# A change to a kernel

A Trainium2 kernel in raw Bass. Each change is traced through the code before it is run; then its result is given, and at the end why.

## The inputs

The reference program's inputs, by name, type and shape:

~~~text
L0_attn_h: float32 [2, 1024, 256]
L0_attn_Wq_c: float32 [256, 64]
L0_attn_Wq_up: float32 [64, 2048]
L0_attn_Wk: float32 [256, 128]
L0_attn_Wv: float32 [256, 128]
L0_attn_W_comp: float32 [4096, 128]
L0_attn_q_norm_w: float32 [128]
L0_attn_k_norm_w: float32 [128]
L0_attn_sink: float32 [16]
L0_attn_Wg: float32 [4, 512, 256]
L0_attn_Wo: float32 [1024, 256]
L0_ffn_weight: float32 [256, 256]
L0_ffn_bias: float32 [256]
~~~

## The kernel

This version passes the check below. Parts that the changes do not touch are left out, as marked.

~~~python
from contextlib import ExitStack
import concourse.bass as bass
import numpy as np
from concourse import mybir
BATCH, SEQ, HID = 2, 1024, 256
HEADS, D, QC = 16, 128, 64
BLK, WIN = 16, 64
ROPE = 64
GROUPS, INTER = 4, 256
# ... lines 10 to 16 stand in the diff
PAIRS = HEADS // 2
KC = HID // P
VW = D + 1
SPAN = WIN + SEQ
SCALE = float(D) ** -0.5
# ... lines 22 to 39 left out
def build(nc, h, wqc, wqup, wk, wv, wcomp, qnw, knw, sink, wg, wo, fw, fb, rope_t, block_t, window_t, out):
    f32, bf16, i32 = mybir.dt.float32, mybir.dt.bfloat16, mybir.dt.int32
    f32r, f16 = mybir.dt.float32r, mybir.dt.float16
    ALU, ACT, AX = mybir.AluOpType, mybir.ActivationFunctionType, mybir.AxisListType
    h_v = h.rearrange("b (j p) c -> p (b j) c", p=P)
    out_v = out.rearrange("b s c -> (b s) c")
    ctx = ExitStack()
    with ctx:
        def sb(name, shape, dt=f32):
            return ctx.enter_context(nc.sbuf_tensor(name, shape, dt))
        def sem(name):
            return ctx.enter_context(nc.semaphore(name))
        H = sb("H", [P, NT, HID])
        ident = sb("ident", [P, P])
        rope_s = sb("rope_s", [P, TPB, TAB])
        level = sb("level", [P, P], bf16)
        keep = sb("keep", [P, HEADS, WIN])
        wqup_p = sb("wqup_p", [P, 2, HEADS * D], f32r)
        xcT = sb("xcT", [P, NT * P], f32r)
# ... lines 59 to 66 stand in the diff
        sinkb = sb("sinkb", [P, HEADS])
        e0, e1w, skp, skm = (sb(n, [P, HEADS]) for n in ("e0", "e1w", "skp", "skm"))
        e1 = sb("e1", [P, PAIRS])
        qw, kw, wqk = (sb(n, [P, 1]) for n in ("qw", "kw", "wqk"))
        room_h, room_comp, room_wg = (sb(n, [P, w]) for n, w in (
            ("room_h", KC * BATCH * SEQ), ("room_comp", BLK * KC * D), ("room_wg", HEADS * INTER)))
        with nc.sbuf_tensor("room_wgT", [P, KC * HEADS * P], f32) as room_wgT:
# ... lines 74 to 80 stand in the diff
        wgT = room_wgT[:, :].rearrange("p (k f) -> p k f", k=KC)
# ... lines 82 to 87 stand in the diff
        sq = part(room_wg, 0, "p (a d) -> p a d", d=D)
        sqk = part(room_wgT, 0, "p (a d) -> p a d", d=D)
        rt1 = part(room_comp, 2048, "p (a d) -> p a d", HEADS * ROPE, d=ROPE)
        rt2 = part(room_comp, 3072, "p (a d) -> p a d", HEADS * ROPE, d=ROPE)
        wqup_s, rest = (CW[:, TPB * n:TPB * (n + 1), :].rearrange("p a n -> p (a n)") for n in range(2))
        fw_s = part(rest, 0, "p (k n) -> p k n", KC * HID, k=KC)
        wk_s, wv_s = (part(rest, 512 + 256 * n, "p (k n) -> p k n", KC * D, k=KC) for n in range(2))
        wqc_s = part(rest, 1024, "p (k n) -> p k n", KC * QC, k=KC)
        ckr, ones = rest[:, 1152:1280], rest[:, 1280:1408]
# ... lines 97 to 100 left out
        ao = part(room_wg, 2048, "p (c a d) -> p c a d", c=2, d=D)
# ... lines 102 to 107 left out
        y, z, x1, res = (room_wo[:, HID * n:HID * (n + 1)] for n in range(4))
        PcT = part(room_wo, 1024, "p (a q) -> p a q", TPB * P, q=P)
# ... lines 110 to 116 left out
        PS = ctx.enter_context(nc.psum_tensor("PS", [P, 8 * 512], f32))
        def bank(b, n=1):
            return PS[:, 512 * b:512 * (b + n)]
        s_h = [sem(f"s_h{g}") for g in range(4)]
        s_tab, s_blk, s_comp, s_wg, s_wo, s_wk, s_wqc, s_wv, s_wq, s_small = (sem(n) for n in (
            "s_tab", "s_blk", "s_comp", "s_wg", "s_wo", "s_wk", "s_wqc", "s_wv", "s_wq", "s_small"))
        s_id = sem("s_id")
        s_ps = sem("s_ps")
        s_eva, s_evd = sem("s_eva"), sem("s_evd")
        s_hi, s_lo = sem("s_hi"), sem("s_lo")
        s_wh, s_wl = sem("s_wh"), sem("s_wl")
# ... lines 128 to 145 stand in the diff
        def ffn_bank(mid):
            return bank(7) if mid else bank(6)
        def wait(eng, s, value):
            if value > 0:
                eng.wait_ge(s, value)
        def groups(t):
            return t % TPB + 1
        def scores(t):
# ... lines 154 to 163 stand in the diff
            return [g for g in range(n) if by_scalar[start + g] != bool(mine)]
        def two(g):
            return gbank(g).rearrange("p (k n) -> p k n", k=2)
        def four(g):
            return gbank(g).rearrange("p (t d) -> p t d", d=D)
# ... lines 169 to 175 left out
        def values(eng, copy, signal, g):
            eng.wait_ge(s_ps, G_V + g + 1)
            t, v = 4 * g, four(G_V + g)
            w = V[:, :, 0:D].rearrange("p (t c) d -> p c t d", c=2)
            n = 3 if g % 2 else 4
            copy(w[:, 1, t:t + 4, :], v)
            copy(w[64:P, 0, t:t + 4, :], v[0:64, :, :])
            copy(w[0:64, 0, t + 1:t + 1 + n, :], v[64:P, 0:n, :]).then_inc(signal, 1)
        def value_weights(eng, copy, mine):
            for g in ours(mine, G_CW, 8):
                eng.wait_ge(s_ps, G_CW + g + 1)
                copy(staged[:, 2 * g:2 * g + 2, :], two(G_CW + g)).then_inc(s_cwd if mine else s_cwa, 1)
        def copied(eng, g):
            if g < 0:
                return
            for first, n, at in ((G_XC, 4, 1), (G_KT, 5, 5)):
                if first <= g < first + n:
                    eng.wait_ge(s_lo, at + g - first + 1)
                    return
            if G_WE <= g < G_CW:
                eng.wait_ge(s_wl, g - G_WE + 1)
                return
            if G_CW <= g < G_FT:
                eng.wait_ge(s_cwa if by_scalar[g] else s_cwd,
                            sum(by_scalar[x] == by_scalar[g] for x in range(G_CW, g + 1)))
                return
            before = [x for x in range(g + 1) if not (G_WE <= x < G_FT or G_XC <= x < G_XC + 4 or G_KT <= x < G_KT + 5)]
            eng.wait_ge(s_eva if by_scalar[g] else s_evd, sum(by_scalar[x] == by_scalar[g] for x in before))
        PARTS = ((0, 0), (1, 0), (0, 1))
# ... lines 205 to 209 left out
        def _(sp):
            for g in range(4):
                sp.dma_start(H[:, 4 * g:4 * g + 4, :], h_v[:, 4 * g:4 * g + 4, :]).then_inc(s_h[g], 16)
            sp.dma_start(wcomp_s[:, :, :], wcomp.rearrange("(m p) d -> p m d", p=P)).then_inc(s_comp, 16)
            sp.dma_start(rope_s[:, :, :], rope_t).then_inc(s_tab, 16)
            sp.dma_start(wg_s[:, :, :], wg.rearrange("g (f p) i -> p (g f) i", p=P)).then_inc(s_wg, 16)
            sp.dma_start(wo_s[:, :, :], wo.rearrange("(k p) n -> p k n", p=P)).then_inc(s_wo, 16)
            sp.dma_start(window, window_t).then_inc(s_tab, 16)
            def queries(t):
                wait(sp, p_cs, t)
                for n, hf, ready in ((0, 0, a_qt), (0, 1, a_qt), (1, 0, d_ql), (1, 1, d_ql)):
                    heads = slice(8 * hf, 8 * hf + 8)
# ... lines 222 to 227 stand in the diff
                    sp.wait_ge(s_cwd, 3)
                    sp.dma_start(cw_rows, staged.rearrange("p h c -> p (h c)")).then_inc(s_cww, 16)
                if i + 1 < NT:
                    queries(i + 1)
# ... lines 232 to 240 stand in the diff
            made = [0]
            def begin(g):
                assert g == made[0]
                if g < G_WE:
                    copied(pe, g - 8)
                return gbank(g)
            def end(ins):
                ins.then_inc(s_ps, 1)
                made[0] += 1
# ... lines 250 to 303 left out
            end(nc.tensor.transpose(b[:, 0:P], K[:, NT, :], ident[:, :]))
            pe.wait_ge(s_wg, 16)
            for g in range(8):
                b = begin(G_WG + g)
                for k in range(KC):
                    for f in range(2):
# ... lines 310 to 315 stand in the diff
                pe.wait_ge(s_wo, 16)
                for g in range(8):
                    copied(pe, G_WG + g)
                    if g >= 4:
                        copied(pe, G_WE + g - 4)
                    b = begin(G_WE + g)
                    for f in range(2):
                        hd = 2 * g + f
# ... lines 324 to 335 left out
            def value_weights():
                pe.wait_ge(s_setd, 1)
                for g in range(8):
                    copied(pe, G_WE + g)
                    copied(pe, G_CW + g - 4)
                    b = begin(G_CW + g)
                    for f in range(2):
                        for n, (kp, wp) in enumerate(PARTS):
                            last = nc.tensor.matmul(b[:, f * HID:(f + 1) * HID], ckTv[:, kp, :], Weff[:, wp, 2 * g + f, :],
                                                    start=n == 0, stop=n == 2)
                    end(last)
            def step(i, front, mid, proj, ffn):
                if front:
                    t = i + 1
# ... lines 350 to 356 stand in the diff
                                                        wqup_p[:, w, n * 512:(n + 1) * 512], start=w == 0, stop=w == 1)
                        last.then_inc(p_q, 1)
                if ffn:
                    pe.wait_ge(g_x1, i - 1)
                    wait(pe, d_fr, i - 2)
                    for k in range(KC):
                        last = nc.tensor.transpose(ffn_bank(mid)[:, HID + k * P:HID + (k + 1) * P],
                                                   x1[:, k * P:(k + 1) * P], ident[:, :])
                    last.then_inc(p_xt, 1)
                def feed_forward():
                    pe.wait_ge(a_xt, i - 1)
                    for k in range(KC):
                        last = nc.tensor.matmul(ffn_bank(mid)[:, HID:2 * HID], x1T[:, k, :], wfT[:, k, :],
                                                start=k == 0, stop=k == KC - 1)
                    last.then_inc(p_f, 1)
                if ffn and not mid:
                    feed_forward()
                if i == 0:
                    pe.wait_ge(s_lo, 10)
                    copied(pe, G_CW + 6)
                    copied(pe, G_CW + 7)
                    pe.wait_ge(s_sets, 1)
                    pe.wait_ge(s_setd, 2)
                if mid:
# ... lines 381 to 387 stand in the diff
                                                    qT[:, qp, 8 * hf:8 * hf + 8, c * WIN:(c + 1) * WIN],
                                                    start=n == 0, stop=n == 2)
                        last.then_inc(p_sw, 1)
                        if ffn and u == 1:
                            feed_forward()
                    first, n = (i // TPB) * NBLK, SUB * groups(i)
                    for hf in range(2):
                        pe.wait_ge(a_tanh, 4 * i + 2 + hf)
# ... lines 396 to 402 left out
                    last.then_inc(p_cs, 1)
# ... lines 404 to 408 left out
                def project_blocks(start, chunks):
                    if 0 in chunks:
                        pe.wait_ge(a_ct, t + 1)
                        if t == 0:
                            pe.wait_ge(s_cwr, 16)
                    end, last = groups(t) - 1, None
# ... lines 415 to 419 left out
                if proj:
                    t = i - 1
                    if i == 1:
                        copied(pe, G_FT)
                    wait(pe, d_y, t)
                    if ffn and mid:
# ... lines 426 to 444 stand in the diff
                        pe.wait_ge(a_tanh, 4 * i + 4)
                    else:
                        pe.wait_ge(d_ao, 2 * i + 1)
                    for pr in (3, 4, 5, 0, 1, 2, 6, 7):
                        if c == 0 and pr in (0, 6):
                            pe.wait_ge(a_ec, 2 * i + 1 + pr // 6)
                        pv = bank((4, 6, 5)[pr // 3])[:, (pr % 3) * VW:(pr % 3 + 1) * VW]
                        last = nc.tensor.matmul(pv, Pm[:, c, 2 * pr:2 * pr + 2, :], V[:, 2 * i + c, :],
                                                start=True, stop=True)
                    last.then_inc(p_pv, 1)
                if mid:
                    values(0)
# ... lines 457 to 488 stand in the diff
            act.dma_start(wk_s[:, :, :], wk.rearrange("(k p) n -> p k n", p=P)).then_inc(s_wk, 16)
            act.dma_start(wqc_s[:, :, :], wqc.rearrange("(k p) n -> p k n", p=P)).then_inc(s_wqc, 16)
            for r in range(2):
# ... lines 492 to 495 left out
            act.dma_start(kw[:, :], knw.rearrange("(p a) -> p a", a=1)).then_inc(s_small, 16)
# ... lines 497 to 499 left out
            def narrow(dst, src, s):
                nc.scalar.activation(dst, src, ACT.Copy).then_inc(s, 1)
            def evac(g, dst, src, scale=1.0):
                act.wait_ge(s_ps, g + 1)
                nc.scalar.mul(dst, src, scale).then_inc(s_eva, 1)
# ... lines 505 to 510 left out
            nc.scalar.activation(wqup_p[:, 0, :], wqup_s[:, :], ACT.Copy).then_inc(s_hi, 1)
            copied(act, G_K + 2)
            copied(act, G_K + 3)
            nc.scalar.activation(sqk, K[:, 0:NT, :], ACT.Square).then_inc(s_sq, 1)
# ... lines 515 to 518 left out
            for g in range(4):
                act.wait_ge(s_ps, G_XC + g + 1)
                nc.scalar.activation(xcT[0:QC, g * 512:(g + 1) * 512], gbank(G_XC + g)[0:QC, :],
                                     ACT.Copy).then_inc(s_hi, 1)
            act.wait_ge(s_blk, 16)
            nc.scalar.activation(level[:, :], tables[:, 0:P], ACT.Copy).then_inc(s_sets, 1)
# ... lines 525 to 529 left out
            act.wait_ge(s_ps, G_V + 4)
            nc.scalar.activation(below, tables[:, P:].unsqueeze(1).to_broadcast([P, HEADS, NBLK]),
                                 ACT.Copy).then_inc(s_sets, 1)
            if by_scalar[G_FS]:
                evac(G_FS, fscale[:, :], gbank(G_FS)[:, 0:1], 1.0 / (HID * HID))
            for g in range(5):
                act.wait_ge(s_ps, G_KT + g + 1)
                if g == 4:
                    act.wait_ge(s_setd, 1)
                nc.scalar.mul(*key_parts(g)[:2], wqk[:, 0:1]).then_inc(s_hi, 1)
            for g in ours(0, G_WG, 8):
                evac(G_WG + g, wgT[:, :, 2 * g * P:2 * g * P + 256], two(G_WG + g))
# ... lines 542 to 548 stand in the diff
                        act.wait_ge(p_q, 2 * i + 3 + hf)
                        wait(act, d_red, 2 * i + 2)
                        wait(act, p_pv, 2 * i)
                        nc.scalar.activation(sq[:, 8 * hf:8 * hf + 8, :],
                                             qbank(hf).rearrange("p (a d) -> p a d", d=D),
                                             ACT.Square).then_inc(a_sq, 1)
                if ffn:
                    act.wait_ge(p_xt, i - 1)
# ... lines 557 to 559 left out
                if mid:
                    for u, b in enumerate((6, 4, 5, 6)):
                        c, hf = divmod(u, 2)
                        if hf == 0:
                            wait(act, g_mask, 2 * i + c - 1)
                        act.wait_ge(p_sw, 4 * i + u + 1)
                        nc.scalar.activation(E[:, c, 8 * hf:8 * hf + 8, :], bank(b).rearrange("p (a q) -> p a q", q=WIN),
                                             ACT.Tanh, scale=1.0 / CAP).then_inc(a_tanh, 1)
                    for c in range(2):
                        act.wait_ge(a_tanh, 4 * i + 2 * c + 2)
                        nc.scalar.activation(E[:, c, :, :], E[:, c, :, :], ACT.Exp, scale=CAP).then_inc(a_es, 1)
                if mid:
                    if i == 0:
                        evac(G_FT, wfT[:, :, :], two(G_FT))
                    act.wait_ge(d_cmax, i + 1)
                    wait(act, p_ct, i)
                    n = SUB * groups(i)
                    for hd in range(HEADS):
                        last = nc.scalar.activation(Ec[:, 0:n, hd], bank(4 + hd // 8)[:, (hd % 8) * n:(hd % 8 + 1) * n], ACT.Exp,
                                                    bias=mn[:, hd:hd + 1], accum_out=sc[:, hd:hd + 1])
                        if hd % 8 == 7:
                            last.then_inc(a_ec, 1)
                if front:
                    for hf in range(2):
                        act.wait_ge(d_qn, 2 * i + 3 + hf)
# ... lines 585 to 602 stand in the diff
            V_ = nc.vector
            since = [0]
            def link(ins):
                ins.then_inc(s_chain, 1)
                since[0] += 1
                dve.wait_ge(s_chain, since[0])
# ... lines 609 to 637 left out
            def evac(g, dst, src, scale=None):
                dve.wait_ge(s_ps, g + 1)
                if scale is None:
                    V_.tensor_copy(dst, src).then_inc(s_evd, 1)
                else:
                    V_.tensor_scalar(dst, src, scale, None, ALU.mult).then_inc(s_evd, 1)
            V_.memset(ones[:, :], 1.0).then_inc(s_id, 1)
# ... lines 645 to 658 left out
            V_.tensor_tensor(wqup_p[:, 1, :], wqup_s[:, :], wqup_p[:, 0, :].bitcast(f32), ALU.subtract).then_inc(s_lo, 1)
# ... lines 660 to 666 left out
            V_.tensor_tensor(K[:, :, :], K[:, :, :], ny[:, 0:NT + 1].unsqueeze(2).to_broadcast([P, NT + 1, D]),
                             ALU.mult).then_inc(s_ks, 1)
# ... lines 669 to 674 left out
            for g in range(4):
                dve.wait_ge(s_hi, g + 2)
                V_.tensor_tensor(xcT[QC:P, g * 512:(g + 1) * 512], gbank(G_XC + g)[0:QC, :],
                                 xcT[0:QC, g * 512:(g + 1) * 512].bitcast(f32), ALU.subtract).then_inc(s_lo, 1)
            dve.wait_ge(s_kr, 1)
            V_.tensor_tensor(K[:, 0:NT, 0:ROPE], rt1[:, :, :], rt2[:, :, :], ALU.add).then_inc(s_kn, 1)
            dve.wait_ge(s_small, 80)
            V_.tensor_reduce(fsum[:, :], fw_s[:, :, :], AX.XY, ALU.add, apply_absolute_value=True).then_inc(s_fs, 1)
            link(V_.scalar_tensor_tensor(wqk[:, :], qw[:, :], SPREAD ** -0.5, kw[:, :], ALU.mult, ALU.mult))
            link(V_.tensor_scalar(skm[:, :], sinkb[:, :], 0.0, None, ALU.max))
            V_.tensor_tensor(skp[:, :], sinkb[:, :], skm[:, :], ALU.subtract).then_inc(s_sm, 1)
            for g in ours(1, G_V, 4):
                values(dve, V_.tensor_copy, s_evd, g)
            if not by_scalar[G_FS]:
                evac(G_FS, fscale[:, :], gbank(G_FS)[:, 0:1], 1.0 / (HID * HID))
            for g in range(4):
                dve.wait_ge(s_hi, 6 + g)
                hi, src, lo = key_parts(g)
                V_.scalar_tensor_tensor(lo, src, wqk[:, 0:1], hi, ALU.mult, ALU.subtract).then_inc(s_lo, 1)
# ... lines 694 to 700 stand in the diff
            for g in ours(1, G_WG, 8):
                evac(G_WG + g, wgT[:, :, 2 * g * P:2 * g * P + 256], two(G_WG + g))
            copied(dve, G_FS)
            link(V_.tensor_scalar(fthr[:, :], fscale[:, :], 1e-10, 0.5, ALU.add, ALU.mult))
            link(V_.tensor_scalar(fthn[:, :], fthr[:, :], -1.0, None, ALU.mult))
            V_.tensor_scalar(fw_a[:, :, :], fw_s[:, :, :], fthr[:, 0:1], fscale[:, 0:1], ALU.is_gt, ALU.mult)
            link(V_.tensor_scalar(fw_b[:, :, :], fw_s[:, :, :], fthn[:, 0:1], fscale[:, 0:1], ALU.is_lt, ALU.mult))
            V_.tensor_tensor(wfT[:, :, :], fw_a[:, :, :], fw_b[:, :, :], ALU.subtract).then_inc(s_fw, 1)
            dve.wait_ge(s_e, 2)
# ... lines 710 to 715 stand in the diff
                row = slice(32 * n + 32, 32 * n + 33)
                if n:
                    link(V_.tensor_copy(skh[:, n - 1, :], left[:, :]))
                    link(V_.tensor_tensor(skr[:, n - 1, :], left[:, :], skh[:, n - 1, :], ALU.subtract))
                    left = skr[:, n - 1, :]
                V_.tensor_copy(below[row, :, NBLK - 1], left[row, :])
            V_.memset(ny[:, :], 1.0).then_inc(s_out, 16)
            V_.memset(nu[:, :], -0.5).then_inc(s_setd, 1)
            link(V_.memset(nx[:, :], 1.0))
# ... lines 725 to 732 stand in the diff
                t = i + 1
                if front:
                    for hf in range(2):
                        dve.wait_ge(a_sq, 2 * t + hf + 1)
                        V_.tensor_reduce(ssq[:, 8 * hf:8 * hf + 8], sq[:, 8 * hf:8 * hf + 8, :], AX.X, ALU.add).then_inc(d_red, 1)
                    dve.wait_ge(d_red, 2 * t + 2)
                    V_.tensor_scalar(nx[:, 0:HEADS], ssq[:, :], SPREAD / D, SPREAD * 1e-6, ALU.mult, ALU.add).then_inc(d_nq, 1)
                if ffn:
                    dve.wait_ge(p_f, i - 1)
                    dve.wait_ge(g_xb, i - 1)
                    wait(dve, g_out, i - 2)
                    V_.tensor_tensor(z[:, :], ffn_bank(mid)[:, HID:2 * HID], x1b, ALU.add).then_inc(d_fr, 1)
                    dve.wait_ge(d_fr, i - 1)
                    chained(V_.bn_stats(bns[:, 1, :], z[:, :]))
                tab = rope_s[:, t % TPB:t % TPB + 1, :]
                def rope_products(hf):
                    heads = slice(8 * hf, 8 * hf + 8)
                    q_rope = by_head(hf)[:, :, 0:ROPE]
                    V_.tensor_tensor(rt2[:, heads, :], q_rope, tab[:, :, ROPE:].to_broadcast([P, 8, ROPE]), ALU.mult)
                    V_.tensor_tensor(q_rope, q_rope, tab[:, :, 0:ROPE].to_broadcast([P, 8, ROPE]), ALU.mult).then_inc(d_rope, 1)
# ... lines 753 to 756 left out
                if mid:
                    dve.wait_ge(p_cs, i + 1)
                    wait(dve, a_ec, 2 * i)
                    V_.tensor_reduce(mn[:, :].rearrange("p (b a) -> p b a", b=2), scores(i), AX.X, ALU.max,
                                     negate=True).then_inc(d_cmax, 1)
# ... lines 762 to 765 left out
                if front:
                    for hf in range(2):
                        heads = slice(8 * hf, 8 * hf + 8)
                        dve.wait_ge(d_rope, 2 * t + hf + 1)
                        for half in range(2):
                            dst, src = (slice(32 * x, 32 * x + 32) for x in (half, 1 - half))
                            last = V_.tensor_tensor(by_head(hf)[:, :, dst], by_head(hf)[:, :, dst], rt2[:, heads, src], ALU.add)
                        last.then_inc(d_add, 1)
                if front:
                    dve.wait_ge(g_rs, t + 1)
                    for hf in range(2):
                        heads = slice(8 * hf, 8 * hf + 8)
                        dve.wait_ge(d_add, 2 * t + hf + 1)
                        V_.tensor_tensor(by_head(hf), by_head(hf),
                                         ny[:, heads].unsqueeze(2).to_broadcast([P, 8, D]), ALU.mult).then_inc(d_qn, 1)
                if first:
                    weights_rest(5, 6, 7)
                def divide(c):
                    dve.wait_ge(p_pv, 2 * i + c + 1)
# ... lines 785 to 788 left out
                    for pv, d, e in zip((full[:, :, :, D], third[:, :, D]), split(dn), split(e1)):
                        chained(V_.tensor_tensor(d, pv, e, ALU.add))
                    if c == 0:
                        dve.wait_ge(a_ec, 2 * i + 2)
                        wait(dve, g_cn, i)
# ... lines 794 to 810 stand in the diff
                    wait(dve, s_qt, 64 * i + 48 + 16 * hf)
                    V_.tensor_tensor(qp[:, 1, heads, :], by_head(hf), qp[:, 0, heads, :], ALU.subtract).then_inc(d_ql, 1)
                if mid:
                    divide(0)
                if front:
                    query_rest(0)
                    query_rest(1)
# ... lines 818 to 824 stand in the diff
                    after_link()
                    sets = slice(0 if proj else 1, 2 if ffn else 1)
                    for n in range(sets.start, sets.stop):
                        chained(V_.bn_aggr(mv[:, n, :], bns[:, n, :]))
                    after_link()
# ... lines 830 to 840 stand in the diff
            G = nc.gpsimd
            G.memset(ident[:, :], 0.0).then_inc(s_setp, 1)
            for bt in range(BATCH):
                last = G.memset(kT[:, :, bt * SPAN:bt * SPAN + WIN], 0.0)
# ... lines 845 to 850 left out
            for bt in range(BATCH):
                t = slice(bt * TPB, bt * TPB + TPB)
                G.tensor_tensor(rt2[:, t, 0:32], K[:, t, 32:64], rope_s[:, :, 96:128], ALU.mult)
                last = G.tensor_tensor(rt2[:, t, 32:64], K[:, t, 0:32], rope_s[:, :, 64:96], ALU.mult)
            last.then_inc(s_kr, 1)
            pool.wait_ge(s_e, 1)
            G.tensor_tensor(keep[:, :, :], window.unsqueeze(1).to_broadcast([P, HEADS, WIN]),
# ... lines 858 to 863 stand in the diff
                    pool.wait_ge(a_es, 2 * i + c + 1)
                    if c == 0 and front:
                        pool.wait_ge(d_red, 2 * t + 2)
                    wait(pool, p_pv, 2 * i + c - 1)
                    G.tensor_tensor(Pm[:, c, :, :], E[:, c, :, :], keep[:, :, :], ALU.mult).then_inc(g_mask, 1)
                if i == -1:
                    pool.wait_ge(s_setd, 2)
                if front:
                    pool.wait_ge(d_nq, t + 1)
                    G.tensor_tensor(ny[:, 0:HEADS], nx[:, 0:HEADS], nu[:, 0:HEADS], ALU.pow).then_inc(g_rs, 1)
                if mid:
                    mask(0)
                if mid:
                    mask(1)
                    pool.wait_ge(d_rc, i + 1)
                    wait(pool, p_ct, i)
# ... lines 880 to 885 stand in the diff
                    G.tensor_tensor(ny[:, both], nx[:, both], nu[:, both], ALU.pow).then_inc(g_rl, 1)
                    pool.wait_ge(g_rl, i)
                if proj:
                    wait(pool, p_xt, i - 1)
                    G.tensor_scalar(x1[:, :], y[:, :], mv[:, 0, 0:1], ny[:, HEADS:HEADS + 1], ALU.subtract,
                                    ALU.mult).then_inc(g_x1, 1)
# ... lines 892 to 897 stand in the diff
                                    ALU.mult).then_inc(g_out, 1)
            all_steps(step)
_INS = ["L0_attn_h", "L0_attn_Wq_c", "L0_attn_Wq_up", "L0_attn_Wk", "L0_attn_Wv", "L0_attn_W_comp",
        "L0_attn_q_norm_w", "L0_attn_k_norm_w", "L0_attn_sink", "L0_attn_Wg", "L0_attn_Wo",
# ... lines 902 to 916 left out
~~~

## The check

Each version is built for the chip and then run in the instruction-level simulator with its race detector on. The run must end, and the outputs must be finite and agree with the reference within bounds. A version can fail by a data race, a semaphore race, a deadlock, NaN or inf, wrong values, a read of memory that it has not written, or a refusal by the build. The simulator fills memory that was never written with NaN and refuses most reads of bytes that still belong to an earlier tile.

## Change 1, to the kernel above

~~~diff
--- before.py
+++ after.py
@@ -10,7 +10,6 @@
 CAP = 50.0
 P = 128
 NT = BATCH * SEQ // P
-EARLY = 12
 SPREAD = 2.0 ** 3.5
 TPB = SEQ // P
 NBLK = SEQ // BLK
@@ -59,8 +58,8 @@
         kT = sb("kT", [P, 2, BATCH * SPAN], f16)
         V = sb("V", [P, 2 * NT, VW])
         ckTs = sb("ckTs", [P, 2, BATCH * NBLK], f16)
-        ckTv = sb("ckTv", [P, 2, BATCH * NBLK], f32r)
-        Weff = sb("Weff", [P, 2, HEADS, HID], f32r)
+        ckTv = sb("ckTv", [P, 2, BATCH * NBLK], f16)
+        Weff = sb("Weff", [P, 2, HEADS, HID], f16)
         CW = sb("CW", [P, CHUNKS, HID])
         wfT = sb("wfT", [P, KC, HID])
         fb_s = sb("fb_s", [P, HID])
@@ -74,7 +73,8 @@
             pass
         staged = room_wgT[:, :].rearrange("p (h c) -> p h c", c=HID)
         cw_rows = nc.dram_tensor("cw_rows", (BATCH * NBLK, HEADS * HID), f32).ap()
-        aoT = sb("aoT", [P, 2, PAIRS, 2, 2, WIN], f32r)
+        aoT = sb("aoT", [P, 2, 2, PAIRS, P], f16)
+        ao16 = sb("ao16", [P, 2, PAIRS, 2, D], f16)
         hT = room_h[:, :].rearrange("p (k b s) -> p k b s", k=KC, b=BATCH)
         wcomp_s = room_comp[:, :].rearrange("p (m d) -> p m d", d=D)
         wg_s = room_wg[:, :].rearrange("p (f i) -> p f i", i=INTER)
@@ -82,6 +82,10 @@
         room_wo, room_K = sb("room_wo", [P, GROUPS * KC * HID]), sb("room_K", [P, (NT + 1) * D])
         wo_s = room_wo[:, :].rearrange("p (k n) -> p k n", n=HID)
         K = room_K[:, :].rearrange("p (t d) -> p t d", d=D)
+        big, big_t, big_d = sb("big", [P, 3]), sb("big_t", [3, 1]), sb("big_d", [3, 3])
+        bound, unit = sb("bound", [P, 3]), sb("unit", [P, 4])
+        v_unit, w_unit, v_inv, w_inv = (unit[:, n:n + 1] for n in range(4))
+        o_inv = sb("o_inv", [P, 1])
         fsum, fscale, fthr, fthn = (sb(n, [P, 1]) for n in ("fsum", "fscale", "fthr", "fthn"))
         def part(room, start, pattern, size=HEADS * D, **axes):
             return room[:, start:start + size].rearrange(pattern, **axes)
@@ -128,18 +132,20 @@
         s_sq, s_ks, s_kr, s_kn = (sem(n) for n in (
             "s_sq", "s_ks", "s_kr", "s_kn"))
         s_fs, s_fw = sem("s_fs"), sem("s_fw")
+        s_big, s_diag, s_unit = sem("s_big"), sem("s_diag"), sem("s_unit")
         s_sm, s_e, s_keep = sem("s_sm"), sem("s_e"), sem("s_keep")
         s_cwa, s_cwd, s_cww, s_cwr = sem("s_cwa"), sem("s_cwd"), sem("s_cww"), sem("s_cwr")
         s_setp, s_sets, s_setd = sem("s_setp"), sem("s_sets"), sem("s_setd")
-        p_q, p_sw, p_cs, p_o, p_qt, p_pv, p_ct, p_at, p_xt, p_f = (sem(n) for n in (
-            "p_q", "p_sw", "p_cs", "p_o", "p_qt", "p_pv", "p_ct", "p_at", "p_xt", "p_f"))
+        p_q, p_sw, p_cs, p_o, p_pv, p_ct, p_xt, p_f = (sem(n) for n in (
+            "p_q", "p_sw", "p_cs", "p_o", "p_pv", "p_ct", "p_xt", "p_f"))
         a_sq, a_tanh, a_es, a_ec, a_qt, a_ct, a_at, a_xt = (sem(n) for n in (
             "a_sq", "a_tanh", "a_es", "a_ec", "a_qt", "a_ct", "a_at", "a_xt"))
         d_nq, d_nl, g_rs = sem("d_nq"), sem("d_nl"), sem("g_rs")
-        d_red, d_qn, d_rope, d_add, d_cmax, d_rc, d_ql, d_ao, d_al, d_fr, d_y = (sem(n) for n in (
-            "d_red", "d_qn", "d_rope", "d_add", "d_cmax", "d_rc", "d_ql", "d_ao", "d_al", "d_fr", "d_y"))
-        g_mask, g_cn, g_rl, g_x1, g_xb, g_out = (sem(n) for n in ("g_mask", "g_cn", "g_rl", "g_x1", "g_xb", "g_out"))
-        s_out, s_qt = sem("s_out"), sem("s_qt")
+        d_red, d_qn, d_rope, d_add, d_cmax, d_rc, d_ql, d_ao, d_fr, d_y = (sem(n) for n in (
+            "d_red", "d_qn", "d_rope", "d_add", "d_cmax", "d_rc", "d_ql", "d_ao", "d_fr", "d_y"))
+        g_mask, g_cn, g_al, g_rl, g_x1, g_xb, g_out = (sem(n) for n in (
+            "g_mask", "g_cn", "g_al", "g_rl", "g_x1", "g_xb", "g_out"))
+        s_out, s_qt, s_ah, s_al = sem("s_out"), sem("s_qt"), sem("s_ah"), sem("s_al")
         s_chain = sem("s_chain")
         def qbank(hf):
             return bank(2 * hf, 2)
@@ -154,10 +160,10 @@
             return PS[:, 2048:3072].rearrange("p (b x) -> p b x", b=2)[:, :, 0:8 * SUB * groups(t)].rearrange(
                 "p b (a n) -> p b a n", a=8)
         NAMES = ("H", 8), ("K", 4), ("CR", 1), ("CK", 1), ("XC", 4), ("V", 4), ("FS", 1), ("KT", 4), ("CKT", 1), \
-            ("WG", 8), ("WE", 8), ("CW", 8), ("FT", 1)
+            ("WG", 8), ("MT", 1), ("MB", 1), ("WE", 8), ("CW", 8), ("FT", 1)
         starts = dict(zip((n for n, _ in NAMES), np.cumsum([0] + [c for _, c in NAMES]).tolist()))
-        G_H, G_K, G_CR, G_CK, G_XC, G_V, G_FS, G_KT, G_CKT, G_WG, G_WE, G_CW, G_FT = starts.values()
-        by_scalar = [g % 2 == 0 if g < G_CW else g - G_CW not in (2, 4, 6) for g in range(G_FT + 1)]
+        G_H, G_K, G_CR, G_CK, G_XC, G_V, G_FS, G_KT, G_CKT, G_WG, G_MT, G_MB, G_WE, G_CW, G_FT = starts.values()
+        by_scalar = [g % 2 == 0 and g not in (G_MT, G_MB) if g < G_CW else g - G_CW not in (2, 4, 6) for g in range(G_FT + 1)]
         def gbank(g):
             return bank(7 if g == G_FT else 4 + (g - G_WE) % 4 if g >= G_WE else g % 8)
         def ours(mine, start, n):
@@ -222,6 +228,19 @@
                     sp.wait_ge(ready, 2 * t + hf + 1)
                     sp.dma_start(qT[:, n, heads, :], qp[:, n, heads, :].rearrange("p a d -> p (a d)"),
                                  transpose=True).then_inc(s_qt, 16)
+            def outputs(i):
+                wait(sp, p_o, i)
+                for n, ready in ((0, a_at), (1, g_al)):
+                    sp.wait_ge(ready, 2 * i + 2)
+                    for r in range(2):
+                        sp.dma_start(aoT[:, n, r, :, :].rearrange("p a (c q) -> p (a c) q", q=WIN),
+                                     ao16[r * WIN:(r + 1) * WIN, n, :, :, :].rearrange("p a c d -> p (a c d)"),
+                                     transpose=True).then_inc(s_ah if n == 0 else s_al, 16)
+                if i >= 2:
+                    store(i)
+            def store(i):
+                sp.wait_ge(g_out, i - 1)
+                sp.dma_start(out_v[(i - 2) * P:(i - 1) * P, :], res[:, :]).then_inc(s_out, 16)
             for i in range(-1, NT + 2):
                 if i == 0:
                     sp.wait_ge(s_cwa, 5)
@@ -232,9 +251,10 @@
                 if i == 0:
                     sp.wait_ge(s_cww, 16)
                     sp.dma_start(CW[:, :, :], cw_rows.rearrange("(g i) (h c) -> (i h) g c", i=SUB, h=HEADS)).then_inc(s_cwr, 16)
-                if i >= 2:
-                    sp.wait_ge(g_out, i - 1)
-                    sp.dma_start(out_v[(i - 2) * P:(i - 1) * P, :], res[:, :]).then_inc(s_out, 16)
+                if 0 <= i < NT:
+                    outputs(i)
+                elif i >= 2:
+                    store(i)
             sp.wait_ge(s_out, 16 * NT + 16)
         @block_ctx.tensor
         def _(pe):
@@ -310,6 +330,12 @@
                         last = nc.tensor.transpose(b[:, (2 * k + f) * P:(2 * k + f + 1) * P],
                                                    wg_s[:, 2 * g + f, k * P:(k + 1) * P], ident[:, :])
                 end(last)
+            pe.wait_ge(s_big, 1)
+            b = begin(G_MT)
+            end(nc.tensor.transpose(b[0:3, 0:P], big[:, :], ident[:, :]))
+            pe.wait_ge(s_diag, 1)
+            b = begin(G_MB)
+            end(nc.tensor.matmul(b[:, 0:3], ones[0:3, :], big_d[:, :], start=True, stop=True))
             for g in range(G_WE - 8, G_WE):
                 copied(pe, g)
             def output_weights():
@@ -350,7 +376,9 @@
                     if t == 0:
                         pe.wait_ge(s_lo, 5)
                     for hf in range(2):
-                        wait(pe, *((d_al, 2 * t - 3) if hf else (a_ct, t - 1)))
+                        wait(pe, d_ql, 2 * t + hf - 1)
+                        if hf:
+                            wait(pe, a_ct, t - 1)
                         for n in (2 * hf, 2 * hf + 1):
                             for w in range(2):
                                 last = nc.tensor.matmul(qbank(hf)[:, (n % 2) * 512:(n % 2 + 1) * 512], xcT[:, t * P:(t + 1) * P],
@@ -381,7 +409,7 @@
                     pe.wait_ge(s_qt, 64 * i + 64)
                     at = i * P + (i // TPB) * WIN
                     for u, b in enumerate((6, 4, 5, 6)):
-                        wait(pe, *((d_ao, 2 * i), (d_al, 2 * i), (d_al, 2 * i), (a_tanh, 4 * i + 1))[u])
+                        wait(pe, *((a_tanh, 4 * i + 1) if u == 3 else (d_ao, 2 * i)))
                         c, hf = divmod(u, 2)
                         for n, (kp, qp) in enumerate(PARTS):
                             last = nc.tensor.matmul(bank(b), kT[:, kp, at + c * WIN:at + c * WIN + P],
@@ -426,19 +454,24 @@
                         pe.wait_ge(d_fr, t)
                     if not mid:
                         project_blocks(True, range(groups(t)))
-                    pe.wait_ge(a_at, 2 * t + 2)
-                    pe.wait_ge(d_al, 2 * t + 2)
-                def project_heads(heads):
-                    for hd in heads:
-                        for n, (ap, wp) in enumerate(PARTS):
-                            last = nc.tensor.matmul(o, aoT[:, ap, hd // 2, hd % 2, :, :].rearrange("p c q -> p (c q)"),
-                                                    Weff[:, wp, hd, :], start=mid and hd == n == 0,
-                                                    stop=not mid and hd == HEADS - 1 and n == 2)
+                    pe.wait_ge(s_ah, 32 * t + 32)
+                def project_high():
+                    for hd in range(HEADS):
+                        for wp in range(2):
+                            last = nc.tensor.matmul(o, aoT[:, 0, hd % 2, hd // 2, :], Weff[:, wp, hd, :],
+                                                    start=mid and hd == wp == 0, stop=False)
+                    return last
+                def project_low():
+                    pe.wait_ge(s_al, 32 * t + 32)
+                    for hd in range(HEADS):
+                        last = nc.tensor.matmul(o, aoT[:, 1, hd % 2, hd // 2, :], Weff[:, 0, hd, :],
+                                                start=False, stop=not mid and hd == HEADS - 1)
                     return last
                 if proj and mid:
-                    project_heads(range(EARLY))
+                    project_high()
                 elif proj:
-                    project_heads(range(HEADS)).then_inc(p_o, 1)
+                    project_high()
+                    project_low().then_inc(p_o, 1)
                 def values(c):
                     pe.wait_ge(g_mask, 2 * i + c + 1)
                     if c == 0:
@@ -457,32 +490,23 @@
                 if i == -1:
                     value_weights()
                 if proj and mid:
-                    project_heads(range(EARLY, HEADS))
+                    project_low()
                     project_blocks(False, range(groups(t))).then_inc(p_o, 1)
                 if mid:
                     values(1)
                 def probs_T(n):
                     chunks = range(4 * n, min(4 * n + 4, groups(i)))
                     for g in chunks:
-                        last = nc.tensor.transpose(bank(n)[:, (g % 4) * P:(g % 4 + 1) * P],
+                        last = nc.tensor.transpose(bank(2 + n)[:, (g % 4) * P:(g % 4 + 1) * P],
                                                    Ec[:, SUB * g:SUB * (g + 1), :], ident[:, :])
                     if groups(i) - 1 in chunks:
                         last.then_inc(p_ct, 1)
-                def output_T(c):
-                    pe.wait_ge(d_ao, 2 * i + c + 1)
-                    for pr in range(PAIRS):
-                        last = nc.tensor.transpose(bank((2, 4)[c], 2)[:, pr * P:(pr + 1) * P], ao[:, c, pr, :], ident[:, :])
-                    last.then_inc(p_at, 1)
                 if mid:
                     pe.wait_ge(g_cn, i + 1)
                     if front:
-                        pe.wait_ge(d_ql, 2 * i + 3)
+                        pe.wait_ge(d_ql, 2 * i + 4)
                     probs_T(0)
                     probs_T(1)
-                    if front:
-                        pe.wait_ge(d_ql, 2 * i + 4)
-                    output_T(0)
-                    output_T(1)
             all_steps(step)
         @block_ctx.scalar
         def _(act):
@@ -542,7 +566,9 @@
             def output_weights():
                 for g in range(8):
                     act.wait_ge(s_ps, G_WE + g + 1)
-                    nc.scalar.activation(Weff[:, 0, 2 * g:2 * g + 2, :], two(G_WE + g), ACT.Copy).then_inc(s_wh, 1)
+                    if g == 0:
+                        act.wait_ge(s_unit, 1)
+                    nc.scalar.mul(Weff[:, 0, 2 * g:2 * g + 2, :], two(G_WE + g), w_unit).then_inc(s_wh, 1)
             def step(i, front, mid, proj, ffn):
                 if front:
                     for hf in range(2):
@@ -585,18 +611,19 @@
                         wait(act, s_qt, 64 * i + 16 + 16 * hf)
                         narrow(qp[:, 0, 8 * hf:8 * hf + 8, :], by_head(hf), a_qt)
                 if i == -1:
-                    value_weights(act, nc.scalar.copy, 0)
-                if mid:
-                    def output_T(c):
-                        act.wait_ge(p_at, 2 * i + c + 1)
-                        narrow(aoT[:, 0, :, :, c, :], bank((2, 4)[c], 2).rearrange("p (a r q) -> p a r q", r=2, q=WIN), a_at)
+                    value_weights(act, lambda dst, src: nc.scalar.mul(dst, src, v_unit), 0)
+                if mid:
+                    def output_high(c):
+                        act.wait_ge(d_ao, 2 * i + c + 1)
+                        wait(act, s_ah, 32 * i)
+                        narrow(ao16[:, 0, :, c, :], ao[:, c, :, :], a_at)
+                    if i == 0:
+                        act.wait_ge(s_cww, 16)
+                    output_high(0)
                     act.wait_ge(p_ct, i + 1)
                     n = groups(i)
-                    narrow(PcT[:, 0:n, :], bank(0, 2)[:, 0:n * P].rearrange("p (a q) -> p a q", q=P), a_ct)
-                    if i == 0:
-                        act.wait_ge(s_cww, 16)
-                    output_T(0)
-                    output_T(1)
+                    narrow(PcT[:, 0:n, :], bank(2, 2)[:, 0:n * P].rearrange("p (a q) -> p a q", q=P), a_ct)
+                    output_high(1)
             all_steps(step)
         @block_ctx.vector
         def _(dve):
@@ -694,7 +721,7 @@
             dve.wait_ge(s_ps, G_CKT + 1)
             hi, src, lo = key_parts(4)
             link(V_.tensor_scalar(ckTv[:, 0, :], src, kw[:, 0:1], None, ALU.mult))
-            V_.scalar_tensor_tensor(ckTv[:, 1, :], src, kw[:, 0:1], ckTv[:, 0, :].bitcast(f32), ALU.mult,
+            V_.scalar_tensor_tensor(ckTv[:, 1, :], src, kw[:, 0:1], ckTv[:, 0, :], ALU.mult,
                                     ALU.subtract).then_inc(s_setd, 1)
             dve.wait_ge(s_hi, 10)
             V_.scalar_tensor_tensor(lo, src, wqk[:, 0:1], hi, ALU.mult, ALU.subtract).then_inc(s_lo, 1)
@@ -710,6 +737,28 @@
             for par in range(2):
                 rows = slice(par * 64, par * 64 + 64)
                 V_.tensor_copy(e1[rows, :], e1w[rows, :].rearrange("p (a r) -> p r a", r=2)[:, par, :])
+            dve.wait_ge(s_wg, 16)
+            dve.wait_ge(s_wo, 16)
+            copied(dve, G_V + 2)
+            copied(dve, G_V + 3)
+            for n, data in enumerate((V[:, :, 0:D].rearrange("p (t c) d -> p c t d", c=2)[:, 1, :, :], wg_s[:, :, :], wo_s[:, :, :])):
+                last = V_.tensor_reduce(big[:, n:n + 1], data, AX.XY, ALU.max, apply_absolute_value=True)
+            last.then_inc(s_big, 1)
+            dve.wait_ge(s_ps, G_MT + 1)
+            V_.tensor_reduce(big_t[:, :], gbank(G_MT)[0:3, 0:P], AX.X, ALU.max).then_inc(s_evd, 1)
+            copied(dve, G_MT)
+            V_.tensor_scalar(big_d[:, :], ident[0:3, 0:3], big_t[:, 0:1], None, ALU.mult).then_inc(s_diag, 1)
+            evac(G_MB, bound[:, :], gbank(G_MB)[:, 0:3])
+            copied(dve, G_MB)
+            link(V_.tensor_tensor(bound[:, 1:2], bound[:, 1:2], bound[:, 2:3], ALU.mult))
+            link(V_.tensor_scalar(bound[:, 0:2], bound[:, 0:2], 2.0 ** -60, None, ALU.max))
+            link(V_.tensor_single_scalar(bound[:, 0:2].bitcast(i32), bound[:, 0:2].bitcast(i32), 0x7F800000, ALU.bitwise_and))
+            link(V_.tensor_scalar(v_inv, bound[:, 0:1], 2.0 ** -13, None, ALU.mult))
+            link(V_.tensor_scalar(w_inv, bound[:, 1:2], float(INTER) * 2.0 ** -14, None, ALU.mult))
+            link(V_.reciprocal(unit[:, 0:2], unit[:, 2:4]))
+            link(V_.tensor_tensor(o_inv[:, :], v_inv, w_inv, ALU.mult))
+            V_.tensor_scalar(e1[:, :], e1[:, :], v_inv, None, ALU.mult)
+            V_.tensor_scalar(V[:, :, D], V[:, :, D], v_inv, None, ALU.mult).then_inc(s_unit, 1)
             dve.wait_ge(s_sets, 2)
             left = sinkb
             for n in range(3):
@@ -725,8 +774,8 @@
             def weights_rest(*groups):
                 for g in groups:
                     dve.wait_ge(s_wh, g + 1)
-                    V_.tensor_tensor(Weff[:, 1, 2 * g:2 * g + 2, :], two(G_WE + g),
-                                     Weff[:, 0, 2 * g:2 * g + 2, :].bitcast(f32), ALU.subtract).then_inc(s_wl, 1)
+                    V_.scalar_tensor_tensor(Weff[:, 1, 2 * g:2 * g + 2, :], two(G_WE + g), w_unit,
+                                            Weff[:, 0, 2 * g:2 * g + 2, :], ALU.mult, ALU.subtract).then_inc(s_wl, 1)
             NORM1, NORM2 = HEADS, HEADS + 1
             def step(i, front, mid, proj, ffn):
                 first = i == -1
@@ -794,17 +843,13 @@
                         V_.reciprocal(rc[:, :], sc[:, :]).then_inc(d_rc, 1)
                     after_link()
                     link(V_.reciprocal(r8[:, :], dn[:, :]))
-                    wait(dve, p_at, 2 * i + c - 1)
+                    wait(dve, g_al, 2 * i + c - 1)
                     for o, pv, r in ((ao[:, c, 0:6, :].rearrange("p (k n) d -> p k n d", k=2), full[:, :, :, 0:D],
                                       split(r8)[0].unsqueeze(3).to_broadcast([P, 2, 3, D])),
                                      (ao[:, c, 6:8, :], third[:, :, 0:D], split(r8)[1].unsqueeze(2).to_broadcast([P, 2, D]))):
                         last = V_.tensor_tensor(o, pv, r, ALU.mult)
                     last.then_inc(d_ao, 1)
                     dve.wait_ge(d_ao, 2 * i + c + 1)
-                def output_rest(c):
-                    dve.wait_ge(a_at, 2 * i + c + 1)
-                    V_.tensor_tensor(aoT[:, 1, :, :, c, :], bank((2, 4)[c], 2).rearrange("p (a r q) -> p a r q", r=2, q=WIN),
-                                     aoT[:, 0, :, :, c, :].bitcast(f32), ALU.subtract).then_inc(d_al, 1)
                 def query_rest(hf):
                     heads = slice(8 * hf, 8 * hf + 8)
                     dve.wait_ge(a_qt, 2 * i + 3 + hf)
@@ -818,7 +863,8 @@
                 if proj:
                     dve.wait_ge(p_o, i)
                     wait(dve, g_x1, i - 1)
-                    V_.tensor_tensor(y[:, :], bank(7)[:, 0:HID], H[:, i - 1, :], ALU.add).then_inc(d_y, 1)
+                    V_.scalar_tensor_tensor(y[:, :], bank(7)[:, 0:HID], o_inv[:, 0:1], H[:, i - 1, :], ALU.mult,
+                                            ALU.add).then_inc(d_y, 1)
                     dve.wait_ge(d_y, i)
                     chained(V_.bn_stats(bns[:, 0, :], y[:, :]))
                 if proj or ffn:
@@ -830,11 +876,9 @@
                     V_.tensor_scalar(nx[:, HEADS + sets.start:HEADS + sets.stop], mv[:, sets, 1], 1e-5, None,
                                      ALU.add).then_inc(d_nl, 1)
                 if i == -1:
-                    value_weights(dve, V_.tensor_copy, 1)
+                    value_weights(dve, lambda dst, src: V_.tensor_scalar(dst, src, v_unit, None, ALU.mult), 1)
                 if mid:
                     divide(1)
-                    output_rest(0)
-                    output_rest(1)
             all_steps(step)
         @block_ctx.gpsimd
         def _(pool):
@@ -858,6 +902,10 @@
                             e0[:, :].unsqueeze(2).to_broadcast([P, HEADS, WIN]), ALU.mult).then_inc(s_keep, 1)
             def step(i, front, mid, proj, ffn):
                 t = i + 1
+                def output_low(c):
+                    pool.wait_ge(a_at, 2 * i + c + 1)
+                    wait(pool, s_al, 32 * i)
+                    G.tensor_tensor(ao16[:, 1, :, c, :], ao[:, c, :, :], ao16[:, 0, :, c, :], ALU.subtract).then_inc(g_al, 1)
                 def mask(c):
                     if i == c == 0:
                         pool.wait_ge(s_keep, 1)
@@ -880,6 +928,7 @@
                     n = SUB * groups(i) - 1
                     G.tensor_tensor(Ec[:, 0:n, :], Ec[:, 0:n, :], rc[:, :].unsqueeze(1).to_broadcast([P, n, HEADS]),
                                     ALU.mult).then_inc(g_cn, 1)
+                    output_low(0)
                 if proj or ffn:
                     both = slice(HEADS if proj else HEADS + 1, HEADS + 2 if ffn else HEADS + 1)
                     pool.wait_ge(d_nl, i)
@@ -892,6 +941,8 @@
                     pool.wait_ge(g_x1, i)
                     wait(pool, d_fr, i - 1)
                     G.tensor_tensor(x1b, x1[:, :], fb_s[:, :], ALU.add).then_inc(g_xb, 1)
+                if mid:
+                    output_low(1)
                 if ffn:
                     pool.wait_ge(s_out, 16 * i - 16)
                     G.tensor_scalar(res[:, :], z[:, :], mv[:, 1, 0:1], ny[:, HEADS + 1:HEADS + 2], ALU.subtract,
~~~

### Trace

1. Hunks in order.
- EARLY goes.
- ckTv and Weff become f16. aoT becomes f16 [P,2,2,8,128], and ao16 is new.
- big, big_t, big_d, bound, unit and o_inv are added.
- Semaphores p_qt, p_at and d_al go; g_al, s_ah, s_al, s_big, s_diag and s_unit come.
- PSUM groups MT and MB are inserted before WE.
- SP gains `outputs` and `store`.
- PE gains MT and MB, new waits on banks 0-6, `project_high` and `project_low`, and moves `probs_T` to banks 2,3. `output_T` goes.
- ACT scales Weff and the staged weights and writes ao16 high.
- DVE computes the units and scales e1, V's column D, Weff low and y.
- Pool writes ao16 low.

2. Group numbers. H0, K8, CR12, CK13, XC14, V18, FS22, KT23, CKT27, WG28, MT36, MB37, WE38, CW46, FT54. MT is on bank 4 and `begin` waits for group 28, also bank 4. MB is on bank 5 and waits for 29. The loop `range(G_WE - 8, G_WE)` then covers 30 to 37, so all groups through MB are evacuated. Both new groups have by_scalar false. DVE increments s_evd once for each, after its WG evacuations, which matches the list in `copied`. FT-CW is 8, still scalar.

3. Can the setup deadlock? PE waits s_big. Before that, DVE needs s_e, s_wg, s_wo, and V groups 20 and 21, none of which follows MT on PE in the printed code. DVE then waits for MT, gives s_diag, and waits for MB. ACT waits s_unit only in `output_weights`, after its WG evacuations. No cycle appears.

4. Same-engine reads on DVE. The Trainium skill's VectorE page says a read directly after a write there is not safe without a semaphore. big_t increments s_evd and `copied(dve, G_MT)` waits; bound does the same with MB. The product, clamp, mask, v_inv, w_inv, reciprocal and o_inv are each linked. The two e1 copies precede many links. V column D is an in-place update; its first writer is in left-out lines, but DVE has waited s_kr from Pool's setup, and DVE's waits on its own linked instructions cover the other case. PE first uses V after `s_setd` 2, which follows s_unit on DVE.

5. Operands. `big` [128,3] transposes to [3,128] in bank 4. `ones[0:3,:]` by `big_d` [3,3] gives [128,3]. Both are fp32. The ones tile was set at the start. Whether fw_a or fw_b share its bytes stands in left-out lines and cannot be judged. The mask 0x7F800000 acts on an int32 view, and it is exact even as a float. PSUM scalar_tensor_tensor operands have one PSUM tensor each.

6. Scaling. v_unit is 2^13/bound0 with max|V| below 2·bound0, so scaled ao stays below 2^14. The Weff bound is INTER·2·bound1, giving below 2^15. Both fit f16, and low parts of ordinary entries remain representable well enough. The denominator sum uses V column D times v_inv, and e1 gets v_inv too, so ao comes out times v_unit. CW gets w_unit through Weff and v_unit at the copy. y multiplies by v_inv·w_inv. All terms of the bank 7 sum agree.

7. Aliasing. The `with` on room_wgT closes before aoT is allocated, so aoT shares its 16384 bytes. New aoT is 4096·2 = 8192 bytes and ao16 another 8192, the same 16384. Staged must be read first: ACT waits `s_cww` 16 before `output_high(0)`, Pool follows through a_at, and SP itself waits s_cww before `outputs(0)`. DVE's reads of wg_s and wo_s precede s_big, which PE waits for before p_q, so sq is written later. y, PcT and ao also come later.

8. Layout. The source for parity r is 64 rows by (a c d) = 2048 columns, the destination [128,16,64]. Block a·2+c lands at aoT[:, n, r, a, c·64:], read as `aoT[:, n, hd % 2, hd // 2, :]`. It matches the old head order. The data is two-byte and 64 rows is a multiple of 16, as the Trainium skill's DMA page requires, and all transposes are on the SP stream, so no two streams transpose at once.

9. Semaphores of the output path. Per tile s_ah and s_al rise by 32. For t=0 PE waits 32, for t=7 256, for t=15 512: full totals, so two DMAs sharing one semaphore cannot mislead. Tile i's DMAs wait p_o i, after PE's reads of tile i-1. ACT overwrites ao16 high after s_ah 32i, and Pool the low part after s_al 32i. Does ACT overwrite the high part before Pool has read it? ACT needs d_ao 2i+c+1, and DVE waited g_al 2i+c-1, Pool's read of tile i-1 half c. That closes it, and covers ao too.

10. PSUM banks. Q half 0 of tile t waits d_ql 2t-1, the previous reader of banks 0,1. Half 1 waits d_ql 2t and a_ct t-1, the last PcT read of banks 2,3. At t=2 these are 4 and 1. `probs_T` in step i waits d_ql 2i+4 when front; at i=15 the earlier a_ct wait in `project_blocks` (t+1=15) covers it. Window score banks 4,5,6 wait d_ao 2i; the transposes that needed d_al are gone. Bank 7 accumulates high, low, then blocks with one start; without mid, blocks start and low stops.

11. Order of the step. In step i DVE's divide(0) gives d_ao 2i+1 and d_rc. ACT has issued a_ec and a_qt before `output_high(0)`. Pool gives g_cn before `output_low(0)`, so PE's probs_T proceeds, then ACT's PcT copy. divide(1) needs values(1), which PE issues before probs_T, and p_o i, which needs outputs(i-1). SP does queries(i+1), then outputs(i), then store(i), whose g_out i-1 belongs to Pool's step i. Last trips: outputs(15) at i=15, store(16) and store(17) after. s_out before step i's g_out is 16i-16, matching. No ring is found.

12. Forecast: no fault follows from the printed lines. The riskiest new access is ao16/aoT over the staged bytes, closed by `act.wait_ge(s_cww, 16)` and SP's own wait. The reuse of banks 2,3 is closed by d_ql 2i+4 and a_ct t-1. The remaining doubt is the unseen placement of fw_a and fw_b beside ones. A pass is expected.

Verdict before the run: it passes the check (chance of passing: 77 in 100).

### Result

The version failed with a data race.

~~~text
PsumBankConflict: PSUM bank conflict (core 0): PE WRITE(PS) and the earlier DVE READ(PS) both use PSUM bank 6, partitions 0-31, and nothing orders them: the earlier instruction is DVE instruction #631 and engine PE is only synchronized with DVE instructions through #627.
Prior Instruction I-5733 : DVE TensorTensor wait:S[g_al]>=30 out=[dt.float32@room_wg_set+3072:[[4096, 128], [1, 768]]] in=[dt.float32@PS_set+2048:[[4096, 128], [1024, 2], [129, 3], [1, 128]], dt.float32@r8_set:[[8, 128], [1, 6], [0, 128]]] op=AluOpType.mult 
Current Instruction I-3416 :  PE Matmult wait:S[d_fr]>=14 out=[dt.float32@PS_set+3328:[[4096, 128], [1, 128]]] in=[dt.float32@ident_set:[[128, 128], [1, 128]], dt.float32@room_wo_set+512:[[2048, 128], [1, 128]]] start_tensor_calc=True stop_tensor_calc=True is_transpose=True tile_size=(128, 128) tile_position=(0, 0) 
~~~

## Trying a fix

PE's `d_fr` value 14 is `i - 2`, so its transpose is in step 16, which has no `mid`; `ffn_bank(mid)` is then bank 6, column 3328. DVE's `g_al` value 30 is `2 * i + c - 1` for i = 15, c = 1: `divide(1)`, whose strided read covers banks 4 and 6. Before the change, `output_T(1)` made PE wait for `d_ao` 32 at the end of step 15. The change deleted it, and `d_fr` 14 and `g_x1` 15 both come from work that does not follow this read. Trace step 10 checked the window scores' `d_ao` wait, but steps without `mid` issue no scores. PE needs `d_ao` at `2 * NT` before its first write to bank 6 after step 15. A wait before the transposes supplies it and also precedes `feed_forward`. In `mid` steps the bank is 7, and the printed score and `values(1)` waits guard the other writes to banks 4 to 6.

~~~diff
--- before.py
+++ after.py
@@ -387,4 +387,6 @@
                 if ffn:
                     pe.wait_ge(g_x1, i - 1)
+                    if not mid:
+                        pe.wait_ge(d_ao, 2 * NT)
                     wait(pe, d_fr, i - 2)
                     for k in range(KC):
~~~

`d_ao` reaches 32 only when both multiplies of step 15's `divide(1)` are done, so the transposes into bank 6 are ordered after the read. DVE reaches that point with `p_pv` 32, `p_o` 15 and `g_al` 30, none of which needs PE's step 16, so no deadlock arises. Step 17 repeats a satisfied wait. What remains is a hidden fault in the last two steps or the f16 accuracy, since outputs have not been compared yet. Chance of passing: 84 in 100.

The patched version passed the check.

The run confirms that the wait closes the race and that the outputs agree; the patched version was not run on a chip. It cures the fault. The transposes into bank 6 in step 16 give up their overlap with `divide(1)` of tile 15, and that overlap was the fault itself. In step 17 the same wait is already met and adds no order. The change keeps all its parts.

## Why change 1 failed

The rule is in the message and in the Trainium skill's PSUM page: a TensorE write and a VectorE read may not meet in one bank and quadrant. On a chip an overlap raises `PSUM_COLLISION` and can corrupt the data read. In the passing kernel, `output_T(1)` protected these lines with its `d_ao` wait, which PE's queue order carried into step 16.

The trace in hindsight. Step 10 went wrong. It covered banks 4, 5 and 6 with "Window score banks 4,5,6 wait d_ao 2i; the transposes that needed d_al are gone", and assumed window scores were the only next writer of bank 6. `return bank(7) if mid else bank(6)` names another one, the feed-forward work of steps 16 and 17.

No step listed the waits that left with `output_T`. After the change, the window-score wait `d_ao` 2i stops at 30 and `values(1)` at 31. Placing `last.then_inc(d_ao, 1)` of `divide(1)` beside PE's `g_x1` wait at i=16 would have shown the gap, since `pe.wait_ge(s_ah, 32 * t + 32)`, which implies `d_ao` 32, stands after the transposes.

Step 12 inherits the error in "no fault follows from the printed lines". Its remaining doubt, the placement of `fw_a` and `fw_b` beside `ones`, brought no fault: the patched version passed without touching it.

To carry over. When a change removes a block together with its waits, list each semaphore value that the block guaranteed and follow the later accesses to the memory that value protected until another wait orders them. Here that includes the drain steps, where `mid` is false and the bank choice switches.
